# A change to a kernel

A Trainium2 kernel in Tile for eight cores. Each change is traced through the code before it is run; then its result is given, and at the end why.

## The inputs

From the reference program:

~~~python
kernel_name = 'mk_sandwich_d1_jaxref_r4_ab5553'
~~~

The reference program's inputs, by name, type and shape, before any split over the cores:

~~~text
L0_attn_x: bfloat16 [4, 1024, 256]
L0_attn_W_state: bfloat16 [256, 256]
L0_attn_b_state: bfloat16 [256]
L0_attn_W_gate: bfloat16 [256, 256]
L0_attn_b_gate: bfloat16 [256]
L0_ffn_n1_w: bfloat16 [256]
L0_ffn_n2_w: bfloat16 [256]
L0_ffn_wq: bfloat16 [256, 256]
L0_ffn_wk: bfloat16 [256, 256]
L0_ffn_wv: bfloat16 [256, 256]
L0_ffn_wo: bfloat16 [256, 256]
L0_ffn_qn_w: bfloat16 [16]
L0_ffn_kn_w: bfloat16 [16]
L0_ffn_gate_w: bfloat16 [4, 256]
L0_ffn_e0_up: bfloat16 [512, 256]
L0_ffn_e0_down: bfloat16 [256, 512]
L0_ffn_e1_w1: bfloat16 [512, 256]
L0_ffn_e1_w2: bfloat16 [512, 256]
L0_ffn_e1_down: bfloat16 [256, 512]
L0_ffn_e2_l1: bfloat16 [512, 256]
L0_ffn_e2_l2: bfloat16 [512, 512]
L0_ffn_e2_l3: bfloat16 [512, 512]
L0_ffn_e2_l4: bfloat16 [256, 512]
L0_ffn_e3_down: bfloat16 [256, 256]
L0_ffn_e3_up: bfloat16 [512, 256]
L0_ffn_e3_out: bfloat16 [256, 512]
~~~

## The kernel

This version passes the check below.

~~~python
import functools
import math
from concourse import bass, mybir
from concourse.libnrt import (
    TRN2_NUM_CORES_PER_NODE,
    PhysicalAddress,
    get_dma_mask_from_physical,
    logical_to_physical_core_id,
)
from concourse.kernels.custom_comms.operand import DstId, remote_transfer
BF = mybir.dt.bfloat16
F32 = mybir.dt.float32
H = mybir.dt.float16
ACT = mybir.ActivationFunctionType
ALU = mybir.AluOpType
AX = mybir.AxisListType
NODE = TRN2_NUM_CORES_PER_NODE
CHIP = [list(range(8))]
PAIRS = [[0, 1], [2, 3], [4, 5], [6, 7]]
EPS = 1.1920929e-07
LN_EPS = 1e-05
N_NEWTON = 5
NEWTON_TOL = 0.02
QK_SAFE = 16.0
B = ("core_a", "core_b")
def input_shard_spec():
    return {
        "L0_attn_x": (B, None, None),
        "L0_attn_W_state": ("hbm", None),
        "L0_attn_W_gate": ("hbm", None),
        "L0_attn_b_state": ("hbm",),
        "L0_attn_b_gate": ("hbm",),
        "L0_ffn_wq": ("hbm", None),
        "L0_ffn_wk": ("hbm", None),
        "L0_ffn_wv": ("hbm", None),
    }
@functools.cache
def _phys(node4):
    return tuple(logical_to_physical_core_id(lg, node4, trn_type="TRN2") for lg in range(NODE))
def _n_arms():
    return NODE if _phys(0) == _phys(1) else 4 * NODE
def _arm_info(arm):
    lg = arm.logical
    rank = lg % 8
    base = lg - rank
    phys = _phys(arm.node_id_4 & 1)
    return rank, [phys[base + r] for r in range(8)], phys[lg]
def _bits(mask):
    return [e for e in range(16) if mask >> e & 1]
def _send(me_phys, dst_phys, engines, sem, src, dst):
    pa = PhysicalAddress.from_phys(dst_phys)
    legal = get_dma_mask_from_physical(me_phys, dst_phys)
    mask = sum(1 << e for e in engines)
    assert mask & ~legal == 0
    return remote_transfer(
        dst_ids=[DstId(rid=pa.rid, pnc=pa.pnc)], dma_engine_mask=mask, remote_sem=sem, src=src, dst=dst
    )
def kernel(tc, ins, outs):
    nc = tc.nc
    out = outs[0]
    I = {k.replace("L0_attn_", "a_").replace("L0_ffn_", "f_"): v for k, v in ins.items()}
    pid = nc.sync.partition_id()
    from contextlib import ExitStack
    with ExitStack() as ctx:
        cst = ctx.enter_context(tc.tile_pool(name="cst", bufs=1))
        wts = ctx.enter_context(tc.tile_pool(name="wts", bufs=1))
        act = ctx.enter_context(tc.tile_pool(name="act", bufs=1))
        rot = ctx.enter_context(tc.tile_pool(name="rot", bufs=2))
        psB = ctx.enter_context(tc.tile_pool(name="psB", bufs=1, space=bass.MemoryType.PSUM))
        turn = [0]
        def smallps(name, shape=(128, 512), dt=F32, slot=None):
            if slot is None:
                slot = turn[0] = 1 - turn[0]
            return psB.tile(list(shape), dt, name=name, tag=f"B{slot}")
        mm = nc.tensor.matmul
        V = nc.vector
        S = nc.scalar
        G = nc.gpsimd
        x_t = act.tile([128, 8, 256], BF, name="x_t")
        xv = I["a_x"][0].rearrange("(n p) c -> p n c", p=128)
        for i in range(4):
            nc.sync.dma_start(out=x_t[:, 2 * i : 2 * i + 2, :], in_=xv[:, 2 * i : 2 * i + 2, :])
        def load_T(key, rows, cols):
            t = wts.tile([128, cols // 128, rows], BF, name=key + "T")
            nc.sync.dma_start_transpose(t[:], I[key][:, :])
            return t
        WsT = load_T("a_W_state", 128, 256)
        WgT = load_T("a_W_gate", 128, 256)
        wqT = load_T("f_wq", 128, 256)
        wkT = load_T("f_wk", 128, 256)
        wvT = load_T("f_wv", 128, 256)
        e0u = load_T("f_e0_up", 512, 256)
        e1a = load_T("f_e1_w1", 512, 256)
        e1b = load_T("f_e1_w2", 512, 256)
        e2l1 = load_T("f_e2_l1", 512, 256)
        e2l2 = load_T("f_e2_l2", 512, 512)
        e2l3 = load_T("f_e2_l3", 512, 512)
        e3d = load_T("f_e3_down", 256, 256)
        e3u = load_T("f_e3_up", 512, 256)
        e0d = load_T("f_e0_down", 256, 512)
        e1d = load_T("f_e1_down", 256, 512)
        e2d = load_T("f_e2_l4", 256, 512)
        e3o = load_T("f_e3_out", 256, 512)
        xT = act.tile([128, 2, 1024], BF, name="xT")
        nc.sync.dma_start_transpose(xT[:], I["a_x"][0])
        S.preload_act_table_set("natural_log_exp_and_others")
        bs_row = cst.tile([1, 128], BF, name="bs_row")
        S.dma_start(out=bs_row[:], in_=I["a_b_state"][:].unsqueeze(0))
        bg_bf = cst.tile([128, 1], BF, name="bg_bf")
        S.dma_start(out=bg_bf[:], in_=I["a_b_gate"][:].unsqueeze(1))
        qk_col = cst.tile([16, 2], BF, name="qk_col")
        qk_row = cst.tile([1, 2, 16], BF, name="qk_row")
        for i, key in enumerate(("f_qn_w", "f_kn_w")):
            S.dma_start(out=qk_col[:, i : i + 1], in_=I[key][:].unsqueeze(1))
            S.dma_start(out=qk_row[:, i, :], in_=I[key][:].unsqueeze(0))
        n1_bf = cst.tile([128, 2], BF, name="n1_bf")
        n2_bf = cst.tile([128, 2], BF, name="n2_bf")
        gate_n = cst.tile([4, 256], BF, name="gate_n")
        G.dma_start(out=n1_bf[:], in_=I["f_n1_w"][:].rearrange("(k p) -> p k", p=128))
        G.dma_start(out=n2_bf[:], in_=I["f_n2_w"][:].rearrange("(k p) -> p k", p=128))
        G.dma_start(out=gate_n[:], in_=I["f_gate_w"][:, :])
        wo_s = wts.tile([128, 2, 16, 32], BF, name="wo_s")
        V.memset(wo_s[:], 0.0)
        for k in range(2):
            S.dma_start(out=wo_s[:, k, :, 0:16], in_=I["f_wo"][k * 128 : (k + 1) * 128, :].rearrange("p (h d) -> p h d", d=16))
        xo = act.tile([128, 4, 256], BF, name="xo")
        half = pid % 2
        nc.sync.dma_start(out=xo[:], in_=I["a_x"][0, bass.ds(half * 512, 512), :].rearrange("(n p) c -> p n c", p=128))
        bg_half = cst.tile([128, 1], F32, name="bg_half")
        G.tensor_scalar(bg_half[:], bg_bf[:], 0.5, None, ALU.mult)
        ident = cst.tile([128, 128], BF, name="ident")
        G.memset(ident[:], 0.0)
        G.affine_select(out=ident[:], in_=ident[:], compare_op=ALU.not_equal, fill=1.0, base=0, pattern=[[-1, 128]], channel_multiplier=1)
        identh = cst.tile([128, 128], H, name="identh")
        G.tensor_copy(identh[:], ident[:])
        rep = cst.tile([16, 3, 4, 2, 16], BF, name="rep")
        G.memset(rep[:], 0.0)
        for i in range(3):
            G.affine_select(out=rep[:, i], in_=rep[:, i], compare_op=ALU.not_equal, fill=1.0, base=0, pattern=[[0, 4], [0, 2], [-1, 16]], channel_multiplier=1)
        for i in range(2):
            G.memset(rep[:, i, :, 1 - i, :], 0.0)
        c256 = cst.tile([128, 128], BF, name="c256")
        G.memset(c256[:], 1.0 / 256)
        ceps = cst.tile([128, 128], BF, name="ceps")
        G.memset(ceps[:], 2.0**-31)
        cneg = cst.tile([128, 128], BF, name="cneg")
        G.memset(cneg[:], -1.0 / 256)
        cdiag = cst.tile([128, 128], BF, name="cdiag")
        G.affine_select(out=cdiag[:], in_=cneg[:], compare_op=ALU.not_equal, fill=255.0 / 256, base=0, pattern=[[-1, 128]], channel_multiplier=1)
        blk = cst.tile([128, 8, 16], H, name="blk")
        G.memset(blk[:], 1.0)
        G.affine_select(out=blk[:], in_=blk[:], compare_op=ALU.is_ge, fill=0.0, base=0, pattern=[[-16, 8], [0, 16]], channel_multiplier=1)
        G.affine_select(out=blk[:], in_=blk[:], compare_op=ALU.is_ge, fill=0.0, base=15, pattern=[[16, 8], [0, 16]], channel_multiplier=-1)
        ones_f = cst.tile([128, 1], F32, name="ones_f")
        G.memset(ones_f[:], 1.0)
        zeros = cst.tile([128, 128], BF, name="zeros")
        G.memset(zeros[:], 0.0)
        ones_b = cst.tile([128, 128], BF, name="ones_b")
        G.memset(ones_b[:], 1.0)
        maskneg = cst.tile([128, 128], F32, name="maskneg")
        G.memset(maskneg[:], 0.0)
        G.affine_select(out=maskneg[:], in_=maskneg[:], compare_op=ALU.is_ge, fill=-1e30, base=0, pattern=[[-1, 128]], channel_multiplier=1)
        ones_row = cst.tile([1, 512], BF, name="ones_row")
        G.memset(ones_row[:], 1.0)
        c06 = cst.tile([128, 1024], BF, name="c06")
        G.memset(c06[:], 0.6)
        mhalf = cst.tile([128, 1], F32, name="mhalf")
        G.memset(mhalf[:], -0.5)
        def small_rsqrt(dst, src, eps):
            t = rot.tile([128, 1], F32, name="rsq")
            V.tensor_scalar(t[:], src, eps, None, ALU.add)
            G.tensor_tensor(dst, t[:], mhalf[:], ALU.pow)
        eps_c = cst.tile([128, 3], F32, name="eps_c")
        G.memset(eps_c[:, 2:3], LN_EPS)
        G.memset(eps_c[:, 0:1], 4 * LN_EPS)
        G.memset(eps_c[:, 1:2], EPS * EPS * LN_EPS)
        ebase = cst.tile([128, 16], F32, name="ebase")
        G.memset(ebase[:], math.e)
        tie = cst.tile([128, 4, 4], F32, name="tie")
        for e in range(4):
            G.memset(tie[:, :, e : e + 1], -6e-8 * e)
        gT = cst.tile([128, 2, 4], BF, name="gT")
        woT = wts.tile([128, 4, 256], BF, name="woT")
        mv = cst.tile([128, 8, 2], F32, name="mv")
        rs = cst.tile([128, 8], F32, name="rs")
        xh = act.tile([128, 8, 256], H, name="xh", tag="t1")
        st = cst.tile([128, 8, 6], F32, name="st")
        xhT = act.tile([128, 2, 1024], H, name="xhT", tag="t2")
        psN_ctx = ExitStack()
        psN = psN_ctx.enter_context(tc.tile_pool(name="psN", bufs=1, space=bass.MemoryType.PSUM))
        z, zg, sP = ([psN.tile([128, 512], F32, name=f"{nm}{h}") for h in range(2)] for nm in ("z", "zg", "sP"))
        for h in range(2):
            for n in range(4 * h, 4 * h + 4):
                V.bn_stats(st[:, n, :], x_t[:, n, :])
                V.bn_aggr(mv[:, n, :], st[:, n, :])
            hs = slice(4 * h, 4 * h + 4)
            S.activation(rs[:, hs], mv[:, hs, 1], ACT.Ln, bias=eps_c[:, 2:3])
            S.activation(rs[:, hs], rs[:, hs], ACT.Exp, scale=-0.5)
        tc.keep_in_program_order(S.preload_act_table_set("exp_and_others"))
        lin = rot.tile([128, 1024], F32, name="lin", tag="f4", bufs=3)
        s0 = act.tile([128, 1024], BF, name="s0", tag="t5")
        pS = act.tile([128, 1024], F32, name="pS", tag="t3")
        for h in range(2):
            sl = slice(h * 512, (h + 1) * 512)
            tp = smallps("tp", (128, 2, 512), H)
            for i in range(4):
                n = h * 4 + i
                V.tensor_scalar(xh[:, n, :], x_t[:, n, :], mv[:, n, 0:1], rs[:, n : n + 1], ALU.subtract, ALU.mult)
                for k in range(2):
                    nc.tensor.transpose(tp[:, k, i * 128 : (i + 1) * 128], xh[:, n, k * 128 : (k + 1) * 128], identh[:])
            S.copy(xhT[:, :, sl], tp[:])
            for k in range(2):
                mm(z[h][:], WsT[:, k, :], xhT[:, k, sl], start=k == 0, stop=False)
            mm(z[h][:], bs_row[:], ones_row[:], start=False, stop=True)
            for k in range(2):
                px_last = mm(zg[h][:], WgT[:, k, :], xhT[:, k, sl], start=k == 0, stop=k == 1)
            V.tensor_tensor_scan(lin[:, sl], c06[:, sl], z[h][:], 0.0 if h == 0 else lin[:, 511:512], ALU.mult, ALU.add)
            S.activation(s0[:, sl], lin[:, sl], ACT.Tanh)
            S.copy(pS[:, sl], z[h][:])
        exp_ok = cst.tile([1, 1], mybir.dt.int32, name="exp_ok")
        qk_prod = cst.tile([1, 16], F32, name="qk_prod")
        qk_max = cst.tile([1, 1], F32, name="qk_max")
        V.tensor_tensor(qk_prod[:], qk_row[:, 0, :], qk_row[:, 1, :], ALU.mult)
        V.tensor_tensor(qk_prod[:], qk_prod[:], qk_prod[:], ALU.mult)
        V.tensor_reduce(qk_max[:], qk_prod[:], AX.X, ALU.max)
        V.tensor_scalar(exp_ok[:], qk_max[:], QK_SAFE * QK_SAFE, None, ALU.is_le)
        eok = nc.values_load(
            exp_ok[0:1, 0:1],
            engines=[mybir.EngineType.PE, mybir.EngineType.Activation, mybir.EngineType.DVE, mybir.EngineType.Pool],
            min_val=0,
            max_val=1,
        )
        n1 = cst.tile([128, 2], F32, name="n1")
        G.tensor_copy(n1[:], n1_bf[:])
        n2 = cst.tile([128, 2], F32, name="n2")
        G.tensor_copy(n2[:], n2_bf[:])
        def add_state(d, h, first, last=False):
            if last:
                pass
            elif h == 0:
                mm(z[0][:, 1:512], ident[:], d[:, 0:511], start=False, stop=True, skip_group_check=True)
            else:
                mm(z[1][:], ident[:], d[:, 511:1023], start=False, stop=True, skip_group_check=True)
            return mm(sP[h][:], ident[:], d[:, h * 512 : (h + 1) * 512], start=first, stop=True, skip_group_check=True)
        for h in range(2):
            add_state(s0, h, True)
        thg = act.tile([128, 1024], H, name="thg", tag="t6")
        newton_ok = cst.tile([1, 1], mybir.dt.int32, name="newton_ok")
        ssq = cst.tile([128, 1], F32, name="ssq")
        for it in range(N_NEWTON):
            y = rot.tile([128, 1024], F32, name="y", tag="f4", bufs=3)
            sq = rot.tile([128, 1024], BF, name="sq", tag="b2", bufs=5)
            a = rot.tile([128, 1024], BF, name="a", tag="b2", bufs=5)
            d = rot.tile([128, 1024], BF, name="d", tag="b2", bufs=5)
            r = rot.tile([128, 1024], F32, name="r", tag="f4", bufs=3)
            for h in range(2):
                sl = slice(h * 512, (h + 1) * 512)
                S.activation(y[:, sl], z[h][:], ACT.Tanh)
                S.activation(sq[:, sl], y[:, sl], ACT.Square)
                V.tensor_tensor(r[:, sl], y[:, sl], sP[h][:], ALU.subtract)
                V.tensor_scalar(a[:, sl], sq[:, sl], -1.0, 1.0, ALU.mult, ALU.add)
                V.tensor_tensor_scan(d[:, sl], a[:, sl], r[:, sl], 0.0 if h == 0 else d[:, 511:512], ALU.mult, ALU.add)
                last = add_state(d, h, False, it == N_NEWTON - 1)
            if it == 1:
                prep_after = last
            if it == 0:
                for h in range(2):
                    S.activation(thg[:, h * 512 : (h + 1) * 512], zg[h][:], ACT.Tanh, bias=bg_half[:], scale=0.5)
            if it == N_NEWTON - 2:
                junk = rot.tile([128, 1024], BF, name="jk", tag="b2", bufs=5)
                S.activation(junk[:], d[:], ACT.Square, accum_out=ssq[:])
                tot = smallps("tot", (1, 1))
                mm(tot[:], ssq[:], ones_f[:], start=True, stop=True)
                V.tensor_scalar(newton_ok[:], tot[:], NEWTON_TOL, None, ALU.is_le)
        nok = nc.values_load(newton_ok[0:1, 0:1], engines=[mybir.EngineType.Activation], min_val=0, max_val=1)
        with tc.If(nok < 1, preferred_fallthrough_block=False):
            for t in range(1024):
                now, prev = (sP[u // 512][:, u % 512 : u % 512 + 1] for u in (t, max(t - 1, 0)))
                if t == 0:
                    S.activation(now, pS[:, 0:1], ACT.Tanh)
                else:
                    S.activation(now, prev, ACT.Tanh, bias=pS[:, t : t + 1])
        o2 = act.tile([128, 1024], H, name="o2")
        for h in range(2):
            sl = slice(h * 512, (h + 1) * 512)
            V.scalar_tensor_tensor(o2[:, sl], thg[:, sl], 1.0, sP[h][:], ALU.add, ALU.mult)
        psN_ctx.close()
        psA = ctx.enter_context(tc.tile_pool(name="psA", bufs=3, space=bass.MemoryType.PSUM))
        def bigps(name):
            return psA.tile([128, 1024], F32, name=name, tag="A")
        def center(src, c):
            oc = psA.tile([128, 2, 512], F32, name="oc", tag="A")
            for co in range(2):
                for ci in range(2):
                    mm(oc[:, co, :], (cdiag if ci == co else cneg)[:], src[:, ci, c * 512 : (c + 1) * 512], start=ci == 0, stop=ci == 1)
            return oc
        tc.keep_in_program_order(S.preload_act_table_set("natural_log_exp_and_others"))
        xcT = act.tile([128, 2, 1024], H, name="xcT", tag="xcT")
        with tc.issue_after(last.ins):
            for c in range(2):
                S.copy(xcT[:, :, c * 512 : (c + 1) * 512], center(xT, c)[:])
        oT = act.tile([128, 2, 1024], H, name="oT", tag="t9")
        oown = act.tile([128, 2, 512], H, name="oown")
        with tc.collective(replica_groups=CHIP, stream="e1", shared_outs=[oT[:], oown[:]], sems=1) as cc:
            for arm in tc.SwitchCoreId([mybir.EngineType.Pool], n=_n_arms()):
                rank, ph, me = _arm_info(arm)
                half_ = rank % 2
                tr = []
                for i, dst in enumerate((rank, rank ^ 1)):
                    tr.append(_send(me, ph[dst], range(8 * i, 8 * i + 5), cc.sems[0].sem, o2[:], oT[:, half_, :]))
                    dh = dst % 2
                    tr.append(_send(me, ph[dst], range(8 * i + 5, 8 * i + 8), cc.sems[0].sem, o2[:, dh * 512 : (dh + 1) * 512], oown[:, half_, :]))
                cc.remote_dma_fused(tr)
            cc.wait_inc(cc.sems[0], 16, acquire=[oT[:], oown[:]])
        qkn_p = smallps("qkn_p", (128, 3))
        for i in range(3):
            mm(qkn_p[:, i : i + 1], rep[:, i].rearrange("p a b c -> p (a b c)"), qk_col[:, i // 2 : i // 2 + 1], start=True, stop=True)
        qkn = cst.tile([128, 3], F32, name="qkn")
        V.tensor_scalar(qkn[:, 0:2], qkn_p[:, 0:2], 0.25, None, ALU.mult)
        V.tensor_copy(qkn[:, 2:3], qkn_p[:, 2:3])
        with tc.high_priority(), tc.issue_after(px_last.ins):
            for g in range(4):
                tp = smallps("tpw", (128, 256), BF)
                for k in range(2):
                    nc.tensor.transpose(tp[:, k * 128 : (k + 1) * 128], wo_s[:, k, g * 4 : (g + 1) * 4, :].rearrange("p h d -> p (h d)"), ident[:])
                S.copy(woT[:, g, :], tp[:])
            tp = smallps("tpg", (128, 8), BF)
            for k in range(2):
                nc.tensor.transpose(tp[:, k * 4 : (k + 1) * 4], gate_n[:, k * 128 : (k + 1) * 128], ident[0:4, 0:4])
            S.copy(gT[:].rearrange("p k e -> p (k e)"), tp[:])
        with tc.high_priority():
            qkvT = wts.tile([128, 2, 3, 128], H, name="qkvT")
            for k in range(2):
                for i, w in enumerate((wqT, wkT)):
                    G.tensor_scalar(qkvT[:, k, i, :], w[:, k, :], n1[:, k : k + 1], None, ALU.mult)
                S.activation(qkvT[:, k, 2, :], wvT[:, k, :], ACT.Copy, scale=n1[:, k : k + 1])
        v_aug = act.tile([128, 8, 8, 32], H, name="v_aug")
        G.memset(v_aug[:], 1.0)
        xsT = act.tile([128, 2, 1024], H, name="xsT", tag="xsT")
        qT = act.tile([128, 2, 1024], H, name="qT", tag="t2")
        kT = act.tile([128, 1024], H, name="kT")
        rv = cst.tile([128, 8], F32, name="rv")
        half_of = [slice(0, 512), slice(512, 1024)]
        def project(c):
            qk0 = psA.tile([128, 2, 512], F32, name="qk0", tag="A")
            for i in range(2):
                for k in range(2):
                    mm(qk0[:, i, :], qkvT[:, k, i, :], xsT[:, k, half_of[c]], start=k == 0, stop=k == 1)
            qkc = rot.tile([128, 2, 512], F32, name="qkc")
            V.tensor_copy(qkc[:], qk0[:])
            return qk0, qkc
        def square_x(c):
            xsq = rot.tile([128, 2, 512], BF, name="xsq")
            S.activation(xsq[:], xsT[:, :, half_of[c]], ACT.Square)
            vt = smallps("vt", (128, 4))
            for n in range(4):
                for k in range(2):
                    mm(vt[:, n : n + 1], xsq[:, k, n * 128 : (n + 1) * 128], c256[:, 0:1], start=k == 0, stop=k == 1)
            rvc = rv[:, c * 4 : c * 4 + 4]
            V.tensor_scalar(rvc, vt[:], 1.0 + EPS, EPS * LN_EPS, ALU.mult, ALU.add)
            G.tensor_tensor(rvc, rvc, mhalf[:].to_broadcast([128, 4]), ALU.pow)
            return xsq
        def mean_square(qk0, xsq):
            qsq = rot.tile([128, 2, 512], H, name="qsq", tag="h2", bufs=2)
            S.activation(qsq[:], qk0[:], ACT.Square, scale=0.25)
            ms = psA.tile([128, 2, 512], F32, name="ms", tag="A")
            for i in range(2):
                for k in range(2):
                    mm(ms[:, i, :], ceps[:], xsq[:, k, :], start=k == 0, stop=False)
            for i in range(2):
                mm(ms[:, i, :], blk[:].rearrange("p a b -> p (a b)"), qsq[:, i, :], start=False, stop=True)
            return ms
        def scale_qk(c, qkc, ms):
            f = rot.tile([128, 2, 512], F32, name="qf", tag="f4", bufs=3)
            S.activation(f[:], ms[:], ACT.Ln, bias=eps_c[:, 1:2])
            S.activation(f[:], f[:], ACT.Exp, scale=-0.5)
            V.scalar_tensor_tensor(kT[:, half_of[c]], qkc[:, 1, :], qkn[:, 2:3], f[:, 1, :], ALU.mult, ALU.mult)
            for e in range(2):
                V.scalar_tensor_tensor(qT[:, e, half_of[c]], qkc[:, 0, :], qkn[:, e : e + 1], f[:, 0, :], ALU.mult, ALU.mult)
        def project_v(c):
            vp = smallps("vp")
            for n in range(4):
                for k in range(2):
                    mm(vp[:, n * 128 : (n + 1) * 128], xsT[:, k, c * 512 + n * 128 : c * 512 + (n + 1) * 128], qkvT[:, k, 2, :], start=k == 0, stop=k == 1)
            V.tensor_tensor(
                v_aug[:, c * 4 : c * 4 + 4, :, 0:16],
                vp[:].rearrange("p (n h d) -> p n h d", n=4, d=16),
                rv[:, c * 4 : c * 4 + 4].unsqueeze(2).unsqueeze(3).to_broadcast([128, 4, 8, 16]),
                ALU.mult,
            )
        with tc.manual_schedule(engines={mybir.EngineType.PE, mybir.EngineType.Activation}):
            ocs = [center(oT, c) for c in range(2)]
            osqs = []
            for c in range(2):
                osq = rot.tile([128, 2, 512], H, name="osq", tag="h2", bufs=2)
                S.activation(osq[:], ocs[c][:], ACT.Square)
                osqs.append(osq)
            for c in range(2):
                var = smallps("var")
                for k in range(2):
                    mm(var[:], c256[:], osqs[c][:, k, :], start=k == 0, stop=k == 1)
                rstd = rot.tile([128, 512], F32, name="rstd")
                S.activation(rstd[:], var[:], ACT.Ln, bias=eps_c[:, 0:1])
                S.activation(rstd[:], rstd[:], ACT.Exp, scale=-0.5)
                oln = rot.tile([128, 2, 512], H, name="oln")
                V.tensor_tensor(oln[:], ocs[c][:], rstd[:].unsqueeze(1).to_broadcast([128, 2, 512]), ALU.mult)
                V.tensor_tensor(xsT[:, :, half_of[c]], oln[:], xcT[:, :, half_of[c]], ALU.add)
            qk0, qkc0 = project(0)
            xsq0 = square_x(0)
            ms0 = mean_square(qk0, xsq0)
            qk1, qkc1 = project(1)
            xsq1 = square_x(1)
            scale_qk(0, qkc0, ms0)
            project_v(0)
            ms1 = mean_square(qk1, xsq1)
            project_v(1)
            scale_qk(1, qkc1, ms1)
        aoS = act.tile([128, 2, 1024], H, name="aoS", tag="t1")
        def units_of(qh, g):
            k0 = 4 * qh
            us = [[(k0, pr, 0)] for pr in range(2)]
            us += [[(k0 + 1, pr, 0), (k0 + 3, pr, 384)] for pr in range(2)]
            us += [[(k0 + 2, 0, 0), (k0 + 2, 1, 256)]]
            us += [[(kt, pr, 0)] for kt in range(k0) for pr in range(2)]
            return us
        def score(qh, g, unit, shift):
            k0 = 4 * qh
            sp = psA.tile([128, 2, 512], F32, name="sp", tag="A")
            ex = rot.tile([128, 2, 512], BF, name="ex", bufs=4)
            for kt, pr, off in unit:
                q0c = max(kt * 128, qh * 512)
                w = (qh + 1) * 512 - q0c
                for j in range(2):
                    rows = slice((2 * g + j) * 32, (2 * g + j) * 32 + 32)
                    mm(sp[:, j, off : off + w], kT[rows, kt * 128 : (kt + 1) * 128], qT[rows, pr, q0c : q0c + w], start=True, stop=True)
                    if shift is not None:
                        for i in range(w // 128):
                            o = off + i * 128
                            mm(sp[:, j, o : o + 128], ones_b[:], shift(j, pr, 4 - w // 128 + i), start=False, stop=True, skip_group_check=True)
            S.activation(ex[:], sp[:], ACT.Exp)
            offs = [off for kt, pr, off in unit if kt >= k0]
            if offs:
                step = 3 if len(offs) == 2 and offs[1] == 384 else 2
                n = len(offs)
                blkv = ex[:].rearrange("p j (b c) -> p j b c", c=128)[:, :, 0 : (n - 1) * step + 1 : step, :]
                G.affine_select(out=blkv, in_=blkv, compare_op=ALU.is_ge, fill=0.0, base=0, pattern=[[0, 2], [0, n], [1, 128]], channel_multiplier=-1)
            return ex
        def weigh(qh, g, unit, ex, av, nleft):
            k0 = 4 * qh
            for kt, pr, off in unit:
                w = (qh + 1) * 512 - max(kt * 128, qh * 512)
                nleft[pr] -= 1
                for j in range(2):
                    strip = 2 * j + pr
                    end = mm(av[strip * 32 : strip * 32 + 32, 512 - w : 512], v_aug[:, kt, 4 * g + strip, :], ex[:, j, off : off + w], start=kt == k0, stop=nleft[pr] == 0, skip_group_check=True, tile_position=(0, strip * 32))
            return end
        def normalise(qh, g, av):
            avT = rot.tile([128, 16, 32], F32, name="avT")
            V.transpose(avT[:].rearrange("p b c -> p (b c)"), av[:])
            rc = rot.tile([128, 16], F32, name="rc")
            V.reciprocal(rc[:], avT[:, :, 16])
            aoT = rot.tile([128, 16, 32], H, name="aoT")
            V.tensor_tensor(aoT[:], avT[:], rc[:].unsqueeze(2).to_broadcast([128, 16, 32]), ALU.mult)
            V.transpose(aoS[:, g, qh * 512 : (qh + 1) * 512], aoT[:].rearrange("p b c -> p (b c)"))
        def attend(groups, shift=None, between=None):
            work = [(qh, g, u, i == 0, i == len(units_of(qh, g)) - 1) for qh, g in groups for i, u in enumerate(units_of(qh, g))]
            exs = {}
            for t in range(-3, len(work)):
                if t + 3 < len(work):
                    qh, g, u, _, _ = work[t + 3]
                    exs[t + 3] = score(qh, g, u, shift)
                if t >= 0:
                    qh, g, u, first, last = work[t]
                    if first:
                        av = smallps("av")
                        nleft = [4 * qh + 4] * 2
                    end = weigh(qh, g, u, exs.pop(t), av, nleft)
                    if last:
                        normalise(qh, g, av)
                if between and t in between:
                    between[t]()
            return end
        x1t = act.tile([128, 4, 256], F32, name="x1t", tag="t3")
        xln = act.tile([128, 4, 256], F32, name="xln")
        oTok = act.tile([128, 4, 256], H, name="oTok", tag="t5")
        def own_tokens():
            tp = smallps("tpo", (128, 4, 256), H)
            for n in range(4):
                for k in range(2):
                    nc.tensor.transpose(tp[:, n, k * 128 : (k + 1) * 128], oown[:, k, n * 128 : (n + 1) * 128], identh[:])
            V.tensor_copy(oTok[:], tp[:])
        def residual(n):
            stt = rot.tile([128, 6], F32, name="stt")
            mvv = rot.tile([128, 2], F32, name="mvv")
            rr = rot.tile([128, 1], F32, name="rr")
            V.bn_stats(stt[:], oTok[:, n, :])
            V.bn_aggr(mvv[:], stt[:])
            small_rsqrt(rr[:], mvv[:, 1:2], 4 * LN_EPS)
            ot = rot.tile([128, 256], F32, name="ot")
            V.tensor_scalar(ot[:], oTok[:, n, :], mvv[:, 0:1], rr[:], ALU.subtract, ALU.mult)
            V.tensor_tensor(x1t[:, n, :], ot[:], xo[:, n, :], ALU.add)
            stt = rot.tile([128, 6], F32, name="stt")
            mvv = rot.tile([128, 2], F32, name="mvv")
            rr = rot.tile([128, 1], F32, name="rr")
            V.bn_stats(stt[:], x1t[:, n, :])
            V.bn_aggr(mvv[:], stt[:])
            small_rsqrt(rr[:], mvv[:, 1:2], LN_EPS)
            V.tensor_scalar(xln[:, n, :], x1t[:, n, :], mvv[:, 0:1], rr[:], ALU.subtract, ALU.mult)
        with tc.manual_schedule(engines={mybir.EngineType.PE}):
            main_tail = attend([(0, 0), (0, 1), (1, 0), (1, 1)], between={7: own_tokens} | {15 + 2 * n: functools.partial(residual, n) for n in range(4)})
        with tc.If(eok < 1, preferred_fallthrough_block=False):
            for qh in range(2):
                for g in range(2):
                    neg = rot.tile([128, 16], F32, name="neg")
                    dg = rot.tile([128, 16, 128], BF, name="dg", tag="f4", bufs=3)
                    for i in range(16):
                        pr, j, qi = i // 8, i // 4 % 2, i % 4
                        qt = qh * 4 + qi
                        rows = slice((2 * g + j) * 32, (2 * g + j) * 32 + 32)
                        sm_ = psA.tile([128, 1024], F32, name="sm_", tag="A")
                        w = (qt + 1) * 128
                        for lo in range(0, w, 512):
                            hi = min(w, lo + 512)
                            mm(sm_[:, lo:hi], qT[rows, pr, qt * 128 : (qt + 1) * 128], kT[rows, lo:hi], start=True, stop=True)
                        V.tensor_tensor(sm_[:, w - 128 : w], sm_[:, w - 128 : w], maskneg[:], ALU.add)
                        V.tensor_reduce(neg[:, i : i + 1], sm_[:, 0:w], AX.X, ALU.max)
                        V.tensor_scalar(neg[:, i : i + 1], neg[:, i : i + 1], -1.0, None, ALU.mult)
                        V.tensor_scalar(dg[:, i, :], ident[:], neg[:, i : i + 1], None, ALU.mult)
                    attend([(qh, g)], shift=lambda j, pr, qi: dg[:, pr * 8 + j * 4 + qi, :])
        seen = cst.tile([128, 1], F32, name="seen")
        S.copy(seen[:], aoS[:, 1, 1023:1024])
        tc.keep_in_program_order(S.preload_act_table_set("gelu_and_others"))
        ao = act.tile([128, 2, 2, 512], H, name="ao")
        with tc.collective(replica_groups=CHIP, stream="e2", shared_outs=[ao[:]], sems=1) as cc:
            for arm in tc.SwitchCoreId([mybir.EngineType.Pool], n=_n_arms()):
                rank, ph, me = _arm_info(arm)
                half_ = rank % 2
                tr = []
                for i, dst in enumerate((rank, rank ^ 1)):
                    dh = dst % 2
                    for g in range(2):
                        tr.append(_send(me, ph[dst], range(8 * i + 4 * g, 8 * i + 4 * g + 4), cc.sems[0].sem, aoS[:, g, dh * 512 : (dh + 1) * 512], ao[:, half_, g, :]))
                cc.remote_dma_fused(tr)
            cc.wait_inc(cc.sems[0], 16, acquire=[ao[:]])
        x2 = act.tile([128, 4, 256], F32, name="x2", tag="t4")
        xfT = act.tile([128, 2, 512], H, name="xfT")
        ss = cst.tile([128, 4], F32, name="ss")
        rx = cst.tile([128, 4], F32, name="rx")
        V.tensor_copy(x2[:, :, 0:64], xln[:, :, 0:64])
        for b in range(2):
            ns = slice(2 * b, 2 * b + 2)
            pp = smallps("pp", (128, 2, 256))
            for n in range(2 * b, 2 * b + 2):
                for sg in range(4):
                    mm(pp[:, n % 2, 0:192], ao[:, sg // 2, sg % 2, n * 128 : (n + 1) * 128], woT[:, sg, 64:256], start=sg == 0, stop=sg == 3)
            V.tensor_tensor(x2[:, ns, 64:256], pp[:, :, 0:192], xln[:, ns, 64:256], ALU.add)
            for n in range(2 * b, 2 * b + 2):
                junk = rot.tile([128, 256], BF, name="junk")
                S.activation(junk[:], x2[:, n, :], ACT.Square, accum_out=ss[:, n : n + 1])
            V.tensor_scalar(rx[:, ns], ss[:, ns], 1.0 / 256, EPS, ALU.mult, ALU.add)
            G.tensor_tensor(rx[:, ns], rx[:, ns], mhalf[:].to_broadcast([128, 2]), ALU.pow)
            tp = psA.tile([128, 2, 256], H, name="tpx", tag="A")
            for n in range(2 * b, 2 * b + 2):
                xf = rot.tile([128, 256], H, name="xf")
                V.tensor_scalar(xf[:], x2[:, n, :], rx[:, n : n + 1], None, ALU.mult)
                for k in range(2):
                    nc.tensor.transpose(tp[:, k, n % 2 * 128 : (n % 2 + 1) * 128], xf[:, k * 128 : (k + 1) * 128], identh[:])
            for k in range(2):
                V.tensor_scalar(xfT[:, k, b * 256 : (b + 1) * 256], tp[:, k, :], n2[:, k : k + 1], None, ALU.mult)
        lp = smallps("lp", (128, 16))
        for n in range(4):
            for k in range(2):
                mm(lp[:, n * 4 : (n + 1) * 4], xfT[:, k, n * 128 : (n + 1) * 128], gT[:, k, :], start=k == 0, stop=k == 1)
        BIG = 3.4028234e38
        small = ctx.enter_context(tc.tile_pool(name="small", bufs=1))
        def sm(name, shape=(128, 4, 4)):
            return small.tile(list(shape), F32, name=name)
        def bc(ap):
            return ap[:].unsqueeze(2).to_broadcast([128, 4, 4])
        lpos, lneg, lg = sm("lpos"), sm("lneg"), sm("lg")
        lp3 = lp[:].rearrange("p (n e) -> p n e", e=4)
        V.tensor_scalar(lpos[:], lp3, 0.0, BIG, ALU.max, ALU.min)
        V.tensor_scalar(lneg[:], lp3, 0.0, -BIG, ALU.min, ALU.max)
        V.tensor_tensor(lg[:], lpos[:], lneg[:], ALU.add)
        m1, pe, psum_, pr_, pt, ge, pt2, m2, sel, pw, den, wt = (
            sm("m1", (128, 4)), sm("pe"), sm("psum_", (128, 4)), sm("pr_"), sm("pt"), sm("ge"), sm("pt2"), sm("m2", (128, 4)), sm("sel"), sm("pw"), sm("den", (128, 4)), sm("wt"),
        )
        V.tensor_reduce(m1[:], lg[:], AX.X, ALU.max)
        V.tensor_tensor(lg[:], lg[:], bc(m1), ALU.subtract)
        G.tensor_tensor(pe[:], ebase[:].rearrange("p (n e) -> p n e", e=4), lg[:], ALU.pow)
        def weights():
            V.tensor_reduce(psum_[:], pe[:], AX.X, ALU.add)
            V.reciprocal(psum_[:], psum_[:])
            V.tensor_tensor(pr_[:], pe[:], bc(psum_), ALU.mult)
            V.tensor_tensor(pt[:], pr_[:], tie[:], ALU.add)
            V.tensor_reduce(m1[:], pt[:], AX.X, ALU.max)
            V.tensor_tensor(ge[:], pt[:], bc(m1), ALU.is_ge)
            V.scalar_tensor_tensor(pt2[:], ge[:], -2.0, pt[:], ALU.mult, ALU.add)
            V.tensor_reduce(m2[:], pt2[:], AX.X, ALU.max)
            V.tensor_tensor(sel[:], pt[:], bc(m2), ALU.is_ge)
            V.tensor_tensor(pw[:], pr_[:], sel[:], ALU.mult)
            V.tensor_reduce(den[:], pw[:], AX.X, ALU.add)
            V.tensor_scalar(den[:], den[:], 1e-8, None, ALU.add)
            V.reciprocal(den[:], den[:])
            V.tensor_tensor(wt[:], pw[:], bc(den), ALU.mult)
            V.tensor_scalar(wt[:, :, 1:2], wt[:, :, 1:2], 0.5, None, ALU.mult)
        hid = ctx.enter_context(tc.tile_pool(name="hid", bufs=1))
        share = {"h21": "xcT", "h0": "xsT", "h1": "t9", "h22": "t2"}
        hidden = {
            name: (act.tile([128, 2, nm, 256], BF, name=name, tag=share[name]) if name in share else hid.tile([128, 2, nm, 256], BF, name=name))
            for name, nm in (("h21", 4), ("h0", 4), ("h22", 4), ("h1", 4), ("h23", 4), ("h31", 2), ("h32", 4))
        }
        def layer(src, nk, wT, nm, name, b):
            res = hidden[name][:, b]
            ps = bigps("hp")
            for m in range(nm):
                for k in range(nk):
                    mm(ps[:, m * 256 : (m + 1) * 256], wT[:, k, m * 128 : (m + 1) * 128], src(k, b), start=k == 0, stop=k == nk - 1)
            S.activation(res.rearrange("p a b -> p (a b)"), ps[:, 0 : nm * 256], ACT.Gelu)
            return lambda k, b: res[:, k, :]
        def layer1(b):
            h1 = hidden["h1"][:, b]
            for mp in range(2):
                ps = bigps("hp1")
                for j, w in enumerate((e1a, e1b)):
                    for m in range(2):
                        o = (2 * j + m) * 256
                        for k in range(2):
                            mm(ps[:, o : o + 256], w[:, k, (2 * mp + m) * 128 : (2 * mp + m + 1) * 128], xf_of(k, b), start=k == 0, stop=k == 1)
                th = rot.tile([128, 512], F32, name="th")
                S.activation(th[:], ps[:, 0:512], ACT.Tanh, scale=0.5)
                t1 = rot.tile([128, 512], F32, name="t1")
                V.scalar_tensor_tensor(t1[:], th[:], 1.0, ps[:, 0:512], ALU.add, ALU.mult)
                V.tensor_tensor(h1[:, 2 * mp : 2 * mp + 2, :].rearrange("p a b -> p (a b)"), t1[:], ps[:, 512:1024], ALU.mult)
            return lambda k, b: h1[:, k, :]
        def xf_of(k, b):
            return xfT[:, k, b * 256 : (b + 1) * 256]
        def down(src, wT, e, *ns):
            for n in ns:
                b, i = divmod(n, 2)
                ps = smallps("dp", (128, 192))
                for k in range(4):
                    mm(ps[:], src(k, b)[:, i * 128 : (i + 1) * 128], wT[:, k, 64:256], start=k == 0, stop=k == 3)
                V.scalar_tensor_tensor(x2[:, n, 64:256], ps[:], wt[:, n, e : e + 1], x2[:, n, 64:256], ALU.mult, ALU.add)
        fin = act.tile([128, 4, 256], BF, name="fin", tag="t6")
        allo = act.tile([128, 32, 256], BF, name="allo")
        def final_ln(lo, hi):
            w = hi - lo
            mvv = rot.tile([128, 2, 2], F32, name="mvf")
            rr = rot.tile([128, 2], F32, name="rrf")
            ctr = []
            for i in range(w):
                stt = rot.tile([128, 6], F32, name="stt")
                V.bn_stats(stt[:], x2[:, lo + i, :])
                V.bn_aggr(mvv[:, i, :], stt[:])
            V.tensor_scalar(rr[:, 0:w], mvv[:, 0:w, 1], LN_EPS, None, ALU.add)
            G.tensor_tensor(rr[:, 0:w], rr[:, 0:w], mhalf[:].to_broadcast([128, w]), ALU.pow)
            for i in range(w):
                V.tensor_scalar(x2[:, lo + i, :], x2[:, lo + i, :], mvv[:, i, 0:1], None, ALU.subtract)
            for i in range(w):
                V.scalar_tensor_tensor(fin[:, lo + i, :], x2[:, lo + i, :], rr[:, i : i + 1], x1t[:, lo + i, :], ALU.mult, ALU.add)
        ov = out.rearrange("b (h n p) c -> p (b h) n c", h=2, p=128)
        def gather(lo, hi):
            dst = allo[:, 8 * lo : 8 * hi, :].rearrange("p (r n) c -> p r n c", r=8)
            with tc.collective(replica_groups=CHIP, stream=f"e3{lo}", shared_outs=[allo[:, 8 * lo : 8 * hi, :]], sems=1) as cc:
                for arm in tc.SwitchCoreId([mybir.EngineType.Pool], n=_n_arms()):
                    rank, ph, me = _arm_info(arm)
                    eng = _bits(get_dma_mask_from_physical(me, ph[0]))[:8]
                    cc.remote_dma_fused([_send(me, ph[0], eng, cc.sems[0].sem, fin[:, lo:hi, :], dst[:, rank])])
                    if rank == 0:
                        cc.wait_inc(cc.sems[0], 64, acquire=[allo[:, 8 * lo : 8 * hi, :]])
            step = 2 // (hi - lo)
            with tc.If(pid == 0, preferred_fallthrough_block=True):
                for r in range(0, 8, step):
                    for n in range(lo, hi) if hi - lo == 1 else [slice(lo, hi)]:
                        nc.sync.dma_start(out=ov[:, r : r + step, n, :], in_=dst[:, r : r + step, n - lo if hi - lo == 1 else slice(0, 2), :])
        for b in range(2):
            h21 = layer(xf_of, 2, e2l1, 4, "h21", b)
            h0 = layer(xf_of, 2, e0u, 4, "h0", b)
            h22 = layer(h21, 4, e2l2, 4, "h22", b)
            if b == 1:
                final_ln(0, 2)
            h1 = layer1(b)
            if b == 0:
                weights()
            h23 = layer(h22, 4, e2l3, 4, "h23", b)
            if b == 1:
                gather(0, 2)
            h31 = layer(xf_of, 2, e3d, 2, "h31", b)
            t0, t1_ = 2 * b, 2 * b + 1
            down(h0, e0d, 0, t0, t1_)
            h32 = layer(h31, 2, e3u, 4, "h32", b)
            if b == 0:
                down(h1, e1d, 1, t0, t1_)
                down(h23, e2d, 2, t0, t1_)
                down(h32, e3o, 3, t0, t1_)
            else:
                with tc.manual_schedule(engines={mybir.EngineType.PE}):
                    down(h1, e1d, 1, 2)
                    down(h23, e2d, 2, 2)
                    down(h1, e1d, 1, 3)
                    down(h32, e3o, 3, 2)
                    down(h23, e2d, 2, 3)
                    down(h32, e3o, 3, 3)
        final_ln(2, 3)
        gather(2, 3)
        final_ln(3, 4)
        gather(3, 4)
~~~

## The check

Each version is built for the chip and then run in the instruction-level simulator with its race detector on. The run must end, and the outputs must be finite and agree with the reference within bounds. A version can fail by a data race, a semaphore race, a deadlock, NaN or inf, wrong values, a read of memory that it has not written, or a refusal by the build. The simulator fills memory that was never written with NaN and refuses most reads of bytes that still belong to an earlier tile. Tile gives a tile its slot at its first write; tiles of one tag take their slots in the order in which the code first writes them, while other ready work may be reordered; a deadlock over slots is found when the kernel is built.

## Change 1, to the kernel above

~~~diff
--- before.py
+++ after.py
@@ -247,6 +247,13 @@
         thg = act.tile([128, 1024], H, name="thg", tag="t6")
         newton_ok = cst.tile([1, 1], mybir.dt.int32, name="newton_ok")
         ssq = cst.tile([128, 1], F32, name="ssq")
+        xcT = act.tile([128, 2, 1024], H, name="xcT", tag="xcT")
+        def centre_x(c, co):
+            sl = slice(c * 512, (c + 1) * 512)
+            xp = smallps("xp")
+            for ci in range(2):
+                mm(xp[:], (cdiag if ci == co else cneg)[:], xT[:, ci, sl], start=ci == 0, stop=ci == 1)
+            S.copy(xcT[:, co, sl], xp[:])
         for it in range(N_NEWTON):
             y = rot.tile([128, 1024], F32, name="y", tag="f4", bufs=3)
             sq = rot.tile([128, 1024], BF, name="sq", tag="b2", bufs=5)
@@ -258,9 +265,11 @@
                 S.activation(y[:, sl], z[h][:], ACT.Tanh)
                 S.activation(sq[:, sl], y[:, sl], ACT.Square)
                 V.tensor_tensor(r[:, sl], y[:, sl], sP[h][:], ALU.subtract)
-                V.tensor_scalar(a[:, sl], sq[:, sl], -1.0, 1.0, ALU.mult, ALU.add)
+                S.activation(a[:, sl], sq[:, sl], ACT.Identity, bias=ones_f[:, 0:1], scale=-1.0)
                 V.tensor_tensor_scan(d[:, sl], a[:, sl], r[:, sl], 0.0 if h == 0 else d[:, 511:512], ALU.mult, ALU.add)
                 last = add_state(d, h, False, it == N_NEWTON - 1)
+                if it in (2, 3):
+                    centre_x(it - 2, h)
             if it == 1:
                 prep_after = last
             if it == 0:
@@ -280,10 +289,15 @@
                     S.activation(now, pS[:, 0:1], ACT.Tanh)
                 else:
                     S.activation(now, prev, ACT.Tanh, bias=pS[:, t : t + 1])
+        def keep_pe_clock(n, ps):
+            for i in range(n):
+                mm(ps[:], zeros[:], c06[:, 0:512], start=True, stop=True, skip_group_check=True)
         o2 = act.tile([128, 1024], H, name="o2")
         for h in range(2):
             sl = slice(h * 512, (h + 1) * 512)
             V.scalar_tensor_tensor(o2[:, sl], thg[:, sl], 1.0, sP[h][:], ALU.add, ALU.mult)
+        with tc.issue_after(last.ins):
+            keep_pe_clock(8, zg[0])
         psN_ctx.close()
         psA = ctx.enter_context(tc.tile_pool(name="psA", bufs=3, space=bass.MemoryType.PSUM))
         def bigps(name):
@@ -295,10 +309,6 @@
                     mm(oc[:, co, :], (cdiag if ci == co else cneg)[:], src[:, ci, c * 512 : (c + 1) * 512], start=ci == 0, stop=ci == 1)
             return oc
         tc.keep_in_program_order(S.preload_act_table_set("natural_log_exp_and_others"))
-        xcT = act.tile([128, 2, 1024], H, name="xcT", tag="xcT")
-        with tc.issue_after(last.ins):
-            for c in range(2):
-                S.copy(xcT[:, :, c * 512 : (c + 1) * 512], center(xT, c)[:])
         oT = act.tile([128, 2, 1024], H, name="oT", tag="t9")
         oown = act.tile([128, 2, 512], H, name="oown")
         with tc.collective(replica_groups=CHIP, stream="e1", shared_outs=[oT[:], oown[:]], sems=1) as cc:
@@ -388,7 +398,7 @@
                 rv[:, c * 4 : c * 4 + 4].unsqueeze(2).unsqueeze(3).to_broadcast([128, 4, 8, 16]),
                 ALU.mult,
             )
-        with tc.manual_schedule(engines={mybir.EngineType.PE, mybir.EngineType.Activation}):
+        with tc.manual_schedule(engines={mybir.EngineType.PE, mybir.EngineType.Activation, mybir.EngineType.DVE}):
             ocs = [center(oT, c) for c in range(2)]
             osqs = []
             for c in range(2):
@@ -405,6 +415,7 @@
                 oln = rot.tile([128, 2, 512], H, name="oln")
                 V.tensor_tensor(oln[:], ocs[c][:], rstd[:].unsqueeze(1).to_broadcast([128, 2, 512]), ALU.mult)
                 V.tensor_tensor(xsT[:, :, half_of[c]], oln[:], xcT[:, :, half_of[c]], ALU.add)
+            keep_pe_clock(8, smallps("idle"))
             qk0, qkc0 = project(0)
             xsq0 = square_x(0)
             ms0 = mean_square(qk0, xsq0)
~~~

### Trace

1. The hunks in order.
 - Hunk 1: `xcT` (act pool, tag "xcT") is created before the Newton loop, and a helper `centre_x(c, co)` takes one psB tile "xp" (tag B0 or B1), runs two matmuls and one `S.copy`.
 - Hunk 2: `a` is made by ScalarE `Identity` with bias `ones_f` and scale -1 instead of by VectorE; `centre_x(it - 2, h)` runs at it 2 and 3.
 - Hunk 3: `keep_pe_clock`, called with 8 and `zg[0]`, before `psN_ctx.close()`.
 - Hunk 4: the old `xcT` block, with two psA "oc" tiles, goes.
 - Hunk 5: the manual schedule also names DVE.
 - Hunk 6: `keep_pe_clock(8, smallps("idle"))`, one more psB tile.

2. `centre_x` coverage. The calls are it=2,h=0: (c 0, co 0); it=2,h=1: (0,1); it=3,h=0: (1,0); it=3,h=1: (1,1). It writes `xcT[:, co, sl]` with sl 0:512 or 512:1024, so the four calls fill [2, 1024] exactly once. The removed code wrote `xcT[:, :, c * 512 : (c + 1) * 512]` from `oc[:, co, :]` with the same weight choice, `cdiag if ci == co else cneg`. Are the sums the same? Start is at ci 0 and stop at ci 1, on operands `cdiag`, `cneg` and `xT` of the same dtype; the result is fp32 in PSUM and is cast to fp16 by the same ScalarE copy. The values agree.

3. Who writes the sources first? `xT` comes from `nc.sync.dma_start_transpose(xT[:], ...)` near the top; `cneg` and `cdiag` come from GpSimd in the constants. All are traced before the loop, so Tile draws the read-after-write edges. Only the time of the read moved.

4. PSUM banks in the loop. psN holds six [128,512] F32 tiles of 2 KiB, which is six banks; psB has two tags of one bank. Together they fill eight, and "xp" adds no bank, only turns on B0/B1. Can "xp" clash with an accumulation group in the same bank, given that a start clears bits over the whole bank (the Trainium skill's PSUM page)? Neither z nor sP lies in a B bank, and each B tile is alone in its bank while live. The z and sP groups stay untouched.

5. Order on B slots. At it=3 the code order is xp(1,0), xp(1,1), then "tot"; next come "qkn_p", "tpw" and so on. Each earlier tile has one reader that depends on nothing later: xp is read by `S.copy`, tot by the `newton_ok` op. The high-priority "tpw" tiles must wait for those first writes, but nothing in Newton reads `woT`. No cycle closes.

6. `S.activation(a[:, sl], sq[:, sl], ACT.Identity, bias=ones_f[:, 0:1], scale=-1.0)`. ScalarE computes func(scale*in+bias), giving 1 - sq, as the former `ALU.mult, ALU.add` did. The bias is a [128,1] F32 SBUF column, filled by `G.memset(ones_f[:], 1.0)`. The output is bf16 in SBUF, so the PSUM narrow-write rule does not apply. Is Identity missing from the active `exp_and_others`? The Trainium skill's ScalarE page says copy and identity appear in every set. The function is found there, and no accumulation in low precision is involved.

7. Same-engine dependency: `sq` is written by ScalarE and read by ScalarE next; Tile tracks that pair. `a` is then read by the VectorE scan, a cross-engine edge that Tile also makes.

8. Tag b2 with 5 slots. First writes go sq0, a0, d0, sq1, a1, d1: d1 takes the slot of sq0, whose last reader is the second half of a0, already past. At it=3: sq3, a3, d3, jk, then sq4, a4, d4; jk needs only d3 and a freed slot from it=2. sq4 follows jk, and jk does not depend on sq4. Moving the writer of `a` leaves this order as it was.

9. `mm(ps[:], zeros[:], c06[:, 0:512], start=True, stop=True, ...)` on `zg[0]`. Shapes: zeros [128,128], c06 [128,512], output [128,512] in one bank; K is 128 on both. `zeros` and `c06` are both set by `G.memset`. Does this destroy a value still needed? `zg[0]` is read only by the `thg` activation at it=0, traced earlier, so the matmul waits on that read. Afterwards only `thg`, in SBUF, is used. The eight matmuls write in queue order on TensorE.

10. Can those writes collide with the o2 reads of `sP` or with the fallback If? They are other banks, since each [128,512] F32 tile fills its own. The tile is still in an open pool: `psN_ctx.close()` stands after the call, so the release follows the eight writes and psA's first writers in those banks wait for it. `last` is still the it=4, h=1 result of `add_state`; `centre_x` does not assign it. The edge from `issue_after` points backwards to an instruction before the If, like the one removed.

11. Removed block: its two "oc" tiles were the first users of psA. The first users are now `center(oT, c)`, with three slots: oc0, oc1, qk0, ms0, qk1, ms1. ms0 needs oc0 free (read by osq0 and oln0), qk1 needs oc1, ms1 needs qk0 (read by qkc0 and qsq0). All these readers stand before the new writer in the text.

12. DVE in the manual schedule. Its text order is: oln0, xsT0, oln1, xsT1, qkc0, rvc0, qkc1, rvc1, three scale ops for c=0, v_aug0, v_aug1, three for c=1. Does a fixed order on three engines deadlock? Here each wait points to earlier text: v_aug0 needs rv from the GpSimd pow of `square_x(0)`, vp0 from TensorE, and the `v_aug` memset above. GpSimd is not pinned, and its pow waits on rvc. `xcT` is complete from the Newton loop before xsT0. No wait points forwards.

13. "idle". B tiles go var0 (s), var1 (other), idle (s), vt0 (other), vt1 (s), vp0 (other), vp1 (s). idle waits for the Ln read of var0, earlier in ACT's order. vt1 waits for idle's own eight matmuls, which no other engine reads. Does the parity shift hurt `av`? In `attend`, groups have 5, 5, 13 and 13 units. `own_tokens` at t=7 falls in the second group: av1 on one slot, tpo on the other, freed by av0's normalise at t=4. av2 then takes av1's slot after its normalise. That holds for either parity.

14. SBUF: `xcT` keeps its tag and pool, with no new SBUF tile. h21 takes the tag after the last read of `xcT` in the manual block. Nothing grows.

15. Weighing. No fault was found. The riskiest new access is the write of `zg[0]` after its useful life; it is closed by the `thg` read at it=0 and by `psN_ctx.close()` coming after the call. Next is pinning DVE, closed by the order listed in step 12. What remains is a builder objection to a tile that is never read, on which the Trainium skill does not say. The forecast is that the version passes.

Verdict before the run: it passes the check (chance of passing: 88 in 100).

### Result

The version passed the check.

## Why change 1 passed

A near version was refused by the build:

~~~text
ValueError: I-410 (InstTensorCopy): ins[0], tensor 'xp_407', is in PSUM, which the Pool engine (nc.gpsimd) cannot read or write, and the compiler refuses it. Issue this instruction on nc.vector or nc.scalar, or give it a tensor in SBUF
~~~

From that version to this one:

~~~diff
--- before.py
+++ after.py
@@ -254,5 +254,5 @@
             for ci in range(2):
                 mm(xp[:], (cdiag if ci == co else cneg)[:], xT[:, ci, sl], start=ci == 0, stop=ci == 1)
-            G.tensor_copy(xcT[:, co, sl], xp[:])
+            S.copy(xcT[:, co, sl], xp[:])
         for it in range(N_NEWTON):
             y = rot.tile([128, 1024], F32, name="y", tag="f4", bufs=3)
~~~

The place most easily broken is the evacuation of "xp". `xp = smallps("xp")` takes a tile from psB, a PSUM pool, because TensorE can write nowhere else. Whatever engine moves it into `xcT` must therefore be able to read PSUM. This version writes `S.copy(xcT[:, co, sl], xp[:])`, and ScalarE reads PSUM.

The near version had `G.tensor_copy(xcT[:, co, sl], xp[:])` in that line and nothing else different. Its message names the instruction (`InstTensorCopy`), the operand (`ins[0]`, tensor `xp_407`) and the rule: the Pool engine cannot read or write PSUM. The Trainium skill's PSUM page states the same for GpSimd.

The other risks close in the code. The four calls of `centre_x` cover both halves and both `co` of `xcT`. The eight matmuls into `zg[0]` come after its only read, the `thg` activation for h = 0 at `it == 0`, and before `psN_ctx.close()`. `ACT.Identity` with bias `ones_f` and scale -1.0 gives 1 - sq, as the VectorE line did. The DVE order inside the manual schedule has no wait that points forwards.

On a chip. No chip run of this version is shown, and a pass in the simulator leaves that open.

The trace in hindsight. The forecast was right. Step 2 covers the changed copy and names it "the same ScalarE copy", but no step tests that engine's access to PSUM, the rule the near version broke.
Step 5 is false in "Each earlier tile has one reader": tot has one and each "xp" has one, but "qkn_p", which it also lists, has two, `qkn[:, 0:2]` and `qkn[:, 2:3]`; the conclusion stands.
The result settles step 15's doubt about an unread tile.

To carry over. When a change adds an instruction that moves a matmul result out of PSUM, check first that its engine can reach PSUM: VectorE and ScalarE can, GpSimd cannot.
